# A change to a kernel

A Trainium2 kernel in raw Bass. Each change is traced through the code before it is run; then its result is given, and at the end why.

## The inputs

The reference program's inputs, by name, type and shape:

~~~text
L0_attn_x: float32 [32, 256, 128]
L0_attn_Wq: float32 [128, 128]
L0_attn_bq: float32 [128]
L0_attn_Wk: float32 [128, 128]
L0_attn_bk: float32 [128]
L0_attn_Wv: float32 [128, 128]
L0_attn_bv: float32 [128]
L0_attn_Wo: float32 [128, 128]
L0_attn_bo: float32 [128]
L0_attn_prior_lambda: float32 []
L0_ffn_gate_w: float32 [12, 128]
L0_ffn_expert_bias: float32 [12]
L0_ffn_w1: float32 [8, 256, 128]
L0_ffn_w2: float32 [8, 128, 256]
~~~

## The kernel

This version passes the check below. Parts that the changes do not touch are left out, as marked.

~~~python
from contextlib import ExitStack
import concourse.bass as bass
from concourse import mybir
F32 = mybir.dt.float32
F32R = mybir.dt.float32r
BF16 = mybir.dt.bfloat16
I32 = mybir.dt.int32
ALU = mybir.AluOpType
ACT = mybir.ActivationFunctionType
AX = mybir.AxisListType
P = 128
def wait(eng, sem, value):
    if not (isinstance(value, int) and value <= 0):
        eng.wait_ge(sem, value)
# ... lines 15 to 21 left out
def build(nc, x, wq, bq, wk, bk, wv, bv, wo, bo, lam, gate, ebias, w1, w2, ident, tri, prior, out, reach):
# ... lines 23 to 30 left out
    KT = L // P
# ... lines 32 to 34 left out
    SEG = ((0, 8), (8, 8), (16, 16), (32, 16), (48, 16), (0, 16), (16, 16), (32, 16), (48, 8), (56, 8))
    NSEG = len(SEG)
    HALF = 5
    TS = max(n for _, n in SEG)
    GS = 256
    groups = [(2 * n * P + FE * (GS - 1)) // GS for _, n in SEG]
    NG = max(groups)
    SLOTS = NG * GS
    FAR = float(8 * SLOTS)
    MAGIC = float(2 ** 23)
    WE = 1024
    RX, RY = 6, 4
    reach += reach % 2
    WIDE = 32 + 2 * reach
    assert reach <= L // 2 - 32
    def through(counts):
        total = [0]
        for c in counts:
            total.append(total[-1] + c)
        return total
    G0 = through(groups)
# ... lines 56 to 65 stand in the diff
        return sum(32 * SEG[i][1] for i in range(q % 2, q + 1, 2))
    assert D == P and FE * 256 == w1.shape[1] and KT == 2 and G * J == H and E == 12 and FE == 8
    sizes = sorted(set(groups))
    xg_all = {(n, i): nc.dram_tensor(f"xg{n}_{i}", (n * GS, 2 * D), BF16).ap() for n in sizes for i in range(2)}
    yg_all = {(n, i): nc.dram_tensor(f"yg{n}_{i}", (n * GS + 16, D), F32).ap() for n in sizes for i in range(2)}
    kq_kept = nc.dram_tensor("kq_kept", (P, 4, L), BF16).ap()
    xg = [xg_all[n, q % 2] for q, n in enumerate(groups)]
    yg = [yg_all[n, q % 2] for q, n in enumerate(groups)]
    with ExitStack() as ctx:
        def sb(name, shape, dt=F32):
            return ctx.enter_context(nc.sbuf_tensor(name, shape, dt))
        def sem(name):
            return ctx.enter_context(nc.semaphore(name))
        x_all = sb("x_all", [P, TILES * D])
# ... lines 80 to 97 left out
        meanvar = sb("meanvar", [P, TS, 2])
# ... lines 99 to 120 left out
        z_gain = sb("z_gain", [P, TS])
        z_scale = sb("z_scale", [P, 2, TS])
        z_bias = sb("z_bias", [P, 2, TS])
# ... lines 124 to 139 left out
        x_cols = sb("x_cols", [P, RX, 2, GS], BF16)
# ... lines 141 to 182 left out
        o_lo = sb("o_lo", [P, L], BF16)
        bo_parts = sb("bo_parts", [P, D], BF16)
        three_rows = sb("three_rows", [P, P], BF16)
        banks = ctx.enter_context(nc.psum_tensor("banks", [P, 8, 512], F32))
        x_in = [sem(f"x_in{s}") for s in range(HALF)]
        consts_in, w1_in, w2_in, gate_in, attn_in = (
            sem("consts_in"), sem("w1_in"), sem("w2_in"), sem("gate_in"), sem("attn_in"))
        zero_in = {k: sem(f"zero_in{k[0]}_{k[1]}") for k in xg_all}
        out_stored = sem("out_stored")
        pool_set, dve_set, pool_split, ffn_ready, tri_ready, attn_ready, attn_pool_ready = (
            sem("pool_set"), sem("dve_set"), sem("pool_split"), sem("ffn_ready"), sem("tri_ready"), sem("attn_ready"),
            sem("attn_pool_ready"))
        waits_met = sem("waits_met")
# ... lines 196 to 202 stand in the diff
        cols_in = [sem(f"cols_in{i}") for i in range(RX)]
        y_out = [sem(f"y_out{i}") for i in range(RY)]
        gathered = [sem(f"gathered{t}") for t in range(TS)]
        kq_in = [sem(f"kq_in{i}") for i in range(2)]
        kq_out = sem("kq_out")
        combined = sem("combined")
        A = {n: sem(f"a_{n}") for n in (
            "stats_done var_ready rstd_ready rstd_step norm_step xn_ready xn_turned xt_hi_ready xt_ready "
            "kq_done kq_hi_ready kq_ready v_done v_ready "
            "raw_done max_done max_step cols_ready cols_turned shift_ready "
            "st_done exp_done pv_done ot_ready ot_turned rden_step o_ready "
            "on_turned o_hi_ready o_ready2 proj_done x_added").split()}
        def tile_cols(t, n=1):
            return x_all[:, bass.ds(t * D, n * D)]
        block = ctx.enter_context(nc.Block())
        @block.sync
        def _(sp):
            x_tiles = x.rearrange("(n p) d -> p n d", p=P)
            xv = x_all[:].rearrange("p (n d) -> p n d", d=D)
            def load_x(q):
                t0, nt = SEG[q]
# ... lines 224 to 250 left out
            def load_cols(q, g):
# ... lines 252 to 254 left out
                wait(sp, C["up_done"], n + 1 - RX)
                sp.dma_start_transpose(x_cols[:, n % RX], xg[q][g * GS:(g + 1) * GS, :]).then_inc(cols_in[n % RX], 16)
            def store_y(q, g):
                n = G0[q] + g
                if g == 0 and q >= 2:
                    used = max((i for i in range(q) if groups[i] == groups[q] and i % 2 == q % 2), default=-1)
                    wait(sp, combined, T0[used + 1])
                wait(sp, C["y_ready"], n + 1)
                rows = yg[q][g * GS:(g + 1) * GS, :]
                sp.dma_start(rows.rearrange("(j p) d -> p j d", p=P), y_rows[:, n % RY]).then_inc(y_out[n % RY], 16)
            def store_out(q):
                t0, nt = SEG[q]
                sp.wait_ge(combined, T0[q + 1])
# ... lines 268 to 277 stand in the diff
                sp.wait_ge(A["kq_hi_ready"], b + 1)
                sp.wait_ge(A["kq_ready"], b + 1)
                wait(sp, kq_in[(b - 1) % 2], 96 * ((b - 1) // 2 + 1))
                for part, rows in enumerate((kq_hi, kq_lo)):
                    sp.dma_start(kq_kept[:, 2 * part:2 * part + 2, :], rows[:]).then_inc(kq_out, 16)
            def operand_rows(b):
                sp.wait_ge(kq_out, 32 * (b + 1))
                wait(sp, A["st_done"], 16 * (b - 1))
                for dst, which, parts in ((k_op, 1, (0, 0, 1)), (q_in, 0, (0, 1, 0))):
                    for r in range(3):
                        sp.dma_start(
                            dst[r::4, b % 2, :, :],
                            kq_kept[:, 2 * parts[r] + which, :].rearrange("(g i) c -> i g c", g=G)).then_inc(kq_in[b % 2], 16)
            experts(0)
            experts(1)
            load_x(3)
            clear(sizes[1], 0)
            load_x(4)
            clear(sizes[1], 1)
            keep_rows(0)
# ... lines 298 to 310 stand in the diff
            experts(9)
            store_out(7)
            store_out(8)
            store_out(9)
            sp.wait_ge(out_stored, 16 * (NSEG - HALF))
        U, Y, GR, TF = (0, 1), (2, 3), 4, 7
        ST, MX, PV, M = (0, 1, 4), (2, 3), 5, (6, 7)
        RK = 256
        @block.tensor
        def _(pe):
            def turn_tokens(q, k):
                m = K0[q] + k
                wait(pe, R["xn_ready"], m + 1)
# ... lines 324 to 336 left out
            def count_ranks(q):
                nt = SEG[q][1]
# ... lines 339 to 347 left out
            def route(q):
                nk = SEG[q][1] // 4
# ... lines 350 to 355 left out
            def load_owners(q, g):
                n = min(8, groups[q] - g)
                return nc.values_load_multi_w_load_instructions(
                    owner[0:1, q % 4, g:g + n], engines=[pe.engine], min_val=0, max_val=(FE - 1) * WE,
                    skip_runtime_bounds_check_because="owner is min(FE - 1) times WE")[1]
            def up(q, g, e):
                n = G0[q] + g
                pe.wait_ge(cols_in[n % RX], 16 * (n // RX + 1))
                wait(pe, C["hi_ready"], n - 1)
                hi, lo = x_cols[:, n % RX, 0, :], x_cols[:, n % RX, 1, :]
# ... lines 366 to 388 left out
            def experts(q, nxt=None):
                held = {}
                ng = groups[q]
                nk = SEG[nxt][1] // 4 if nxt else 0
                pe.wait_ge(R["owners_ready"], q + 1)
                f = 8 + 2 * nk if nk else 0
                for g in range(max(ng + 2, f + 4 if nk else 0)):
                    if g == 0:
                        held.update(zip(range(8), load_owners(q, 0)))
                    if g < ng:
                        up(q, g, held[g])
                    if g % 8 == 7 and g + 1 < ng:
                        held.update(zip(range(g + 1, g + 9), load_owners(q, g + 1)))
                    if 2 <= g < ng + 2:
                        down(q, g - 2, held.pop(g - 2))
                    if 8 <= g < f and g % 2 == 0:
                        turn_tokens(nxt, (g - 8) // 2)
                    if 9 <= g < f and g % 2 == 1:
                        gate_logits(nxt, (g - 9) // 2)
                    if nk and g == f + 3:
                        count_ranks(nxt)
# ... lines 410 to 415 left out
            def banks_back(q, nxt=None):
                pe.wait_ge(C["hi_ready"], G0[q + 1])
                pe.wait_ge(C["y_ready"], G0[q + 1])
                if nxt:
                    pe.wait_ge(R["xtf_ready"], K0[nxt + 1])
                    pe.wait_ge(R["ranks_read"], nxt + 1)
# ... lines 422 to 426 left out
            experts(0)
            experts(1, 2)
# ... lines 429 to 446 left out
            def raw_half(par, v, k):
                gp, qt, j = v // 8, v % 8 // 4, v % 4
                r, g = 32 * j, 2 * gp + k
                return pe.matmul(banks[:, MX[v % 2], bass.ts(k, L)],
                                 q_in[r:r + 32, par, g, bass.ts(qt, P)], k_op[r:r + 32, par, g, :],
                                 start=k == 0, stop=True, skip_group_check=True)
            def score_half(b, par, u, k):
                gp, kt, j = u // 8, u % 8 // 4, u % 4
                r, g = 32 * j, 2 * gp + k
                return pe.matmul(banks[:, ST[(16 * b + u) % 3], bass.ts(k, L)], k_op[r:r + 32, par, g, bass.ts(kt, P)],
                                 q_op[r:r + 32, g, :], start=k == 0, stop=True, skip_group_check=True)
            def four_scores(b, par, u, rb, rpar, v):
                if rb is not None:
                    pe.wait_ge(kq_in[rpar], 96 * (rb // 2 + 1))
                if b is not None:
                    wait(pe, A["shift_ready"], 2 * b + u // 8 + 1)
                for k in range(2):
                    for i in range(2):
                        if b is not None:
                            if k == 0:
                                wait(pe, A["exp_done"], 16 * b + u + i - 2)
                            score_half(b, par, u + i, k)
                        if rb is not None:
# ... lines 470 to 472 left out
            def add_band(bank, tile, r):
                i = 4 * tile + r
                c0, c1 = max(0, 32 * i - reach), min(L, 32 * i + 32 + reach)
                first = c0 - 32 * i + reach
                return pe.matmul(banks[32 * r:32 * r + 32, bank, :].rearrange("p (k c) -> p k c", k=2)[:, :, c0:c1],
                                 thirds[:], bc(band_parts[:, first:first + c1 - c0], 1, 2),
# ... lines 479 to 489 left out
            def weighted(b, par, w):
# ... lines 491 to 497 left out
                for j in range(J):
                    mm = pe.matmul(banks[32 * j:32 * j + 32, PV, bass.ts(k, L)],
                                   v_op[:, par, kt, J * (2 * gp + k) + j, :],
# ... lines 501 to 503 left out
            def turn_cols(b, par, gp):
# ... lines 505 to 511 left out
            def turn(b, par, ahead=True, main=True, behind=True):
                nxt = 1 - par
                for s in range(8):
                    rb, rpar, v = (b, par, 2 * s + 10) if s < 3 else (b + 1, nxt, 2 * s - 6)
                    raws = main if s < 3 else ahead
                    four_scores(b if main else None, par, 2 * s, rb if raws else None, rpar, v)
                    if raws:
                        prior_to_raws(v)
                    if main:
                        prior_to_scores(b, 2 * s)
                    if s == 0:
                        if behind:
                            weighted(b - 1, nxt, 6)
                    if s == 1:
                        if behind:
                            weighted(b - 1, nxt, 7)
                        if ahead:
# ... lines 529 to 536 left out
                    if s == 2:
                        if main:
                            weighted(b, par, 0)
                        if b + 2 < NBATCH:
                            turn_tokens_of(b + 2)
                    if s == 3:
                        if main:
                            weighted(b, par, 1)
                            wait(pe, A["v_ready"], min(b + 2, NBATCH))
                            turn_cols(b, par, 1)
                        if b + 2 < NBATCH:
                            project(b + 2)
                    if s == 4:
                        if main:
                            weighted(b, par, 2)
                        if behind:
                            wait(pe, A["ot_ready"], 2 * b)
                            wait(pe, A["o_ready2"], b - 1)
                            wait(pe, A["shift_ready"], 2 * b + 2 if main else 2 * b)
# ... lines 556 to 563 left out
                    if s == 5:
                        if main:
                            weighted(b, par, 3)
                        if behind:
# ... lines 568 to 571 left out
                    if s == 6:
                        if main:
                            weighted(b, par, 4)
                        if behind:
# ... lines 576 to 583 left out
                    if s == 7:
                        if ahead:
# ... lines 586 to 588 left out
                            turn_cols(b + 1, nxt, 0)
                        if main:
                            weighted(b, par, 5)
            turn_tokens_of(0)
            project(0)
            turn(-1, 1, main=False, behind=False)
            turn(0, 0, behind=False)
            for b in range(1, NBATCH - 1):
                if b in PHASES:
                    q, nxt = PHASES[b]
                    banks_left(b)
                    experts(q, nxt)
                    banks_back(q, nxt)
                turn(b, b % 2)
            turn(NBATCH - 1, 1, ahead=False)
            turn(NBATCH, 0, ahead=False, main=False)
            route(9)
            experts(8)
            experts(9)
        @block.scalar
        def _(act):
            def token_cols(q, k):
                m = K0[q] + k
                wait(act, R["xn_turned"], m + 1)
                wait(act, R["gate_done"], m - 1)
                act.activation(xt_f[:, k % 2, :], banks[:, TF, :], ACT.Copy).then_inc(R["xtf_ready"], 1)
            def weigh(q):
                wait(act, R["gap_ready"], q + 1)
                wait(act, R["weights_ready"], q)
                nt = SEG[q][1]
                act.activation(tanh_gap[:, 0:nt], gap[:, 0:nt], ACT.Tanh, scale=0.5).then_inc(R["tanh_ready"], 1)
            def route(q):
# ... lines 621 to 626 stand in the diff
                wait(act, C["lo_ready"], n - 2)
                act.activation(h_f[:, n % 3, :], banks[:, U[n % 2], :], ACT.Silu)
                wait(act, C["down_done"], n - 3)
                act.activation(h_hi[:, n % 4, :], banks[:, U[n % 2], :], ACT.Silu).then_inc(C["hi_ready"], 1)
            def take_y(q, g):
                n = G0[q] + g
                wait(act, C["down_done"], n + 1)
# ... lines 634 to 646 stand in the diff
                        token_cols(nxt, (g - 8) // 2)
                    if nk and g == f + 3:
# ... lines 649 to 655 stand in the diff
                wait(act, A["xn_turned"], b + 1)
                wait(act, A["v_done"], b)
                act.activation(a_xt_hi[:], banks[:, M[0], 0:L], ACT.Copy).then_inc(A["xt_hi_ready"], 1)
            def high_part(b):
                wait(act, A["kq_done"], b + 1)
                wait(act, kq_out, 32 * b)
                for which in range(2):
# ... lines 663 to 669 stand in the diff
                        wait(act, A["ot_turned"], 2 * b - 2)
                        act.activation(ot_sb[:, 2:4, :].rearrange("p g c -> p (g c)"),
                                       banks[:, PV, :], ACT.Copy).then_inc(A["ot_ready"], 1)
                    if s == 6 and main:
                        wait(act, A["pv_done"], 8 * b + 4)
                        wait(act, A["ot_turned"], 2 * b)
                        act.activation(ot_sb[:, 0:2, :].rearrange("p g c -> p (g c)"),
                                       banks[:, PV, :], ACT.Copy).then_inc(A["ot_ready"], 1)
                    for u in (2 * s, 2 * s + 1):
                        if main:
                            q = u // 4
                            wait(act, A["st_done"], 16 * b + u + 1)
# ... lines 682 to 687 stand in the diff
                        high_part(b + 2)
                    if s == 5 and behind:
                        wait(act, A["on_turned"], b)
                        wait(act, A["proj_done"], b - 1)
# ... lines 692 to 707 stand in the diff
            pool.memset(zeros[:], 0.0)
            pool.memset(scan0[:], 0.0)
            pool.memset(scan1[:], 0.0)
            pool.memset(scan2[:], 0.0)
            pool.memset(base[:], FAR)
            pool.memset(ones_h[:], 1.0)
            pool.iota(first_slot[:], pattern=[[GS, NG]], base=0, channel_multiplier=0,
                      allow_small_or_imprecise_dtypes=True)
            pool.iota(rank[:], pattern=[[-1, E]], base=E, channel_multiplier=0,
                      allow_small_or_imprecise_dtypes=True).then_inc(pool_set, 1)
            pool.memset(neg_half[:], -0.5)
            pool.memset(q_in[:], 0.0).then_inc(pool_set, 1)
            def token_root(q, h):
                pool.wait_ge(R["aggr_done"], H0[q] + h + 1)
                half = slice(8 * h, 8 * h + 8)
                pool.tensor_scalar(var_eps[:, half], meanvar[:, half, 1], EPS, 1.0, ALU.add,
                                   ALU.mult).then_inc(R["eps_added"], 1)
# ... lines 725 to 727 left out
            def token_roots(q):
                for h in range(SEG[q][1] // 8):
                    token_root(q, h)
            def pace(paced, c):
                if paced:
                    pool.wait_ge(paced[0], paced[1 + c])
            def scatter_rows(q, t0, t1, paced=None):
                if t0 == 0:
                    pool.wait_ge(R["split_done"], K0[q + 1])
                    pool.wait_ge(R["slots_ready"], q + 1)
                    pool.wait_ge(zero_in[groups[q], q % 2], 32)
                    if q >= 2:
                        pool.wait_ge(C["up_done"], G0[q - 1])
                for t in range(t0, t1):
                    for c in range(2):
                        pace(paced, c)
                        pool.indirect_dma_start(
# ... lines 745 to 753 stand in the diff
                        pool.wait_ge(y_out[r], 16 * ((G0[q + 1] - r + RY - 1) // RY))
                wait(pool, combined, T0[q] + t1 - TS)
                for t in range(t0, t1):
                    for c in range(2):
                        pace(paced, c)
                        i = (T0[q] + t) % TS
                        pool.indirect_dma_start(
                            y_back[:, i, c, :], None, yg[q],
                            bass.IndirectOffsetOnAxis(slots[:, q % 4, c, t:t + 1], 0)).then_inc(gathered[i], 16)
            def attention_constants():
                n = [0]
                def done(ins):
                    n[0] += 1
                    ins.then_inc(pool_split, 1)
                    pool.wait_ge(pool_split, n[0])
                def split(hi, lo, src):
                    done(pool.tensor_copy(hi, src))
                    return pool.tensor_tensor(lo, src, hi, ALU.subtract)
# ... lines 772 to 776 left out
                split(wq_hi[:], wq_lo[:], wq_s[:])
                split(wk_hi[:], wk_lo[:], wstage[:, 1, :])
                split(wv_hi[:], wv_lo[:], wstage[:, 2, :])
                split(wo_hi[:], wo_lo[:], wstage[:, 3, :]).then_inc(attn_pool_ready, 1)
            def root(S, b, n, ve, rs, mv):
                wait(pool, S["var_ready"], b + 1)
                alone(pool, waits_met)
                pool.tensor_scalar(ve[:], mv[:, :, 1], EPS, 1.0, ALU.add, ALU.mult).then_inc(S["rstd_step"], 1)
# ... lines 785 to 787 left out
            def norm_apply(S, b, tile0, n, mv, rs, dst):
                wait(pool, S["var_ready"], b + 1)
                wait(pool, S["xn_turned"], b)
                pool.tensor_tensor(dst[:], tile_cols(tile0, n).rearrange("p (t d) -> p t d", d=D),
                                   bc(mv[:, :, 0], 2, D), ALU.subtract).then_inc(S["norm_step"], 1)
                wait(pool, S["norm_step"], b + 1)
                wait(pool, S["rstd_ready"], b + 1)
                pool.tensor_tensor(dst[:], dst[:], bc(rs[:], 2, D), ALU.mult).then_inc(S["xn_ready"], 1)
# ... lines 796 to 798 left out
            def spread(rows, q, t0, t1, b, steps, first=0):
                n = 2 * (t1 - t0)
                normed = b + (first > 5)
                for t in range(t0, t1):
                    at = [first + (2 * (t - t0) + c) * steps // n for c in range(2)]
                    if normed * 8 + 6 <= b * 8 + at[0] and normed + 3 < NBATCH:
                        batch_norm(normed + 3)
                        normed += 1
                    same = at[0] == at[1]
                    counts = [16 * b + 2 * at[0] + (1 if same else 2), 16 * b + 2 * at[1] + 2]
                    rows(q, t, t + 1, (A["st_done"], *counts))
                if normed * 8 + 6 <= b * 8 + first + steps and normed + 3 < NBATCH:
                    batch_norm(normed + 3)
            def beside_block(rows, q, t0, t1, block, done="y_ready", root=True):
                n = 2 * (t1 - t0)
                ng = groups[block]
                halves = list(range(SEG[block + 1][1] // 8)) if root else []
                for i, t in enumerate(range(t0, t1)):
                    after = [1 + (2 * i + c) * ng // n for c in range(2)]
                    while halves and after[1] > 1 + 3 * halves[0]:
                        token_root(block + 1, halves.pop(0))
                    rows(q, t, t + 1, (C[done], G0[block] + after[0], G0[block] + after[1]))
            def norm_turns(b0, b1):
                for b in range(b0, b1):
                    batch_norm(b + 3)
            token_roots(0)
            scatter_rows(0, 0, 2)
            token_roots(1)
            scatter_rows(0, 2, 8)
            scatter_rows(1, 0, 8)
# ... lines 829 to 851 stand in the diff
            token_roots(9)
            beside_block(scatter_rows, 9, 0, 8, 8, "hi_ready", False)
            beside_block(gather_rows, 7, 12, 16, 9, "hi_ready", False)
            beside_block(gather_rows, 8, 0, 8, 9, "hi_ready", False)
            gather_rows(9, 0, 8)
        @block.vector
        def _(dve):
            def norm_stats(S, b, tile0, n, st, mv):
                q = next(i for i in range(HALF) if SEG[i][0] + SEG[i][1] > tile0)
                dve.wait_ge(combined, T0[q] + tile0 + n - SEG[q][0])
                wait(dve, S["stats_done"], b)
                for t in range(n):
                    i = dve.bn_stats(st[:, t, :], tile_cols(tile0 + t))
# ... lines 865 to 876 left out
            def token_stats(q, k):
                t0 = SEG[q][0]
                if k == 0 and q < HALF:
                    dve.wait_ge(x_in[q], 16)
                if k == 0 and q >= HALF:
                    dve.wait_ge(A["x_added"], (t0 + SEG[q][1]) // KT)
                for t in range(4 * k, 4 * k + 4):
                    i = dve.bn_stats(stats[:, t, :], tile_cols(t0 + t))
                i.then_inc(R["stats_done"], 1)
            def token_moments(q, h):
                dve.wait_ge(R["stats_done"], K0[q] + 2 * h + 2)
                wait(dve, R["xn_ready"], K0[q])
                for t in range(8 * h, 8 * h + 8):
                    i = dve.bn_aggr(meanvar[:, t, :], stats[:, t, :])
                i.then_inc(R["aggr_done"], 1)
            def token_norm(q, k, c):
                dve.wait_ge(R["rstd_done"], H0[q] + k // 2 + 1)
                wait(dve, R["xn_turned"], K0[q])
                for t in range(4 * k + 2 * c, 4 * k + 2 * c + 2):
                    i = dve.tensor_scalar(xn[:, t, :], tile_cols(SEG[q][0] + t), meanvar[:, t, 0:1],
                                          rstd[:, t:t + 1], ALU.subtract, ALU.mult)
                if c == 1:
                    i.then_inc(R["xn_ready"], 1)
            def token_parts(q, k):
# ... lines 901 to 907 left out
                dve.tensor_tensor(xs[:, q % 2, four, D:2 * D], xn[:, four, :], xs[:, q % 2, four, 0:D],
                                  ALU.subtract).then_inc(R["split_done"], 1)
            def first_choice(q):
                nt = SEG[q][1]
# ... lines 912 to 916 left out
                link(dve.tensor_tensor(ranked[:, 0:nt], eq[:, 0:nt], bc(rank[:], 1, nt), ALU.mult))
                link(dve.tensor_reduce(first0[:, 0:nt], ranked[:, 0:nt], AX.X, ALU.max))
                link(dve.tensor_tensor(hot0[:, 0:nt], bc(rank[:], 1, nt), bc(first0[:, 0:nt], 2, E), ALU.is_equal))
            def second_choice(q):
                nt = SEG[q][1]
                link(dve.scalar_tensor_tensor(masked[:, 0:nt], hot0[:, 0:nt], LOWEST, logits[:, 0:nt], ALU.mult, ALU.add))
                link(dve.tensor_reduce(top1[:, 0:nt], masked[:, 0:nt], AX.X, ALU.max))
                wait(dve, R["tanh_ready"], q)
                dve.tensor_tensor(gap[:, 0:nt], top0[:, 0:nt], top1[:, 0:nt], ALU.subtract).then_inc(R["gap_ready"], 1)
                link(dve.tensor_tensor(eq[:, 0:nt], masked[:, 0:nt], bc(top1[:, 0:nt], 2, E), ALU.is_equal))
                link(dve.tensor_tensor(ranked[:, 0:nt], eq[:, 0:nt], bc(rank[:], 1, nt), ALU.mult))
# ... lines 928 to 930 left out
                dve.tensor_tensor(chosen[:, 0:nt * E].rearrange("p (t e) -> p t e", e=E), hot0[:, 0:nt], hot1[:, 0:nt],
                                  ALU.add).then_inc(R["chosen_ready"], 1)
            def weights(q):
                nt = SEG[q][1]
                dve.wait_ge(R["tanh_ready"], q + 1)
                dve.tensor_scalar(wts[:, q % 4, 0, 0:nt], tanh_gap[:, 0:nt], 0.25, 0.25, ALU.mult, ALU.add)
                dve.tensor_scalar(wts[:, q % 4, 1, 0:nt], tanh_gap[:, 0:nt], -0.25, 0.25, ALU.mult,
                                  ALU.add).then_inc(R["weights_ready"], 1)
                dve.wait_ge(R["weights_ready"], q + 1)
                dve.scalar_tensor_tensor(z0[:, 0:nt], first0[:, 0:nt], float(E - FE), wts[:, q % 4, 0, 0:nt], ALU.is_le, ALU.mult)
                link(dve.scalar_tensor_tensor(z1[:, 0:nt], first1[:, 0:nt], float(E - FE), wts[:, q % 4, 1, 0:nt],
                                              ALU.is_le, ALU.mult))
                link(dve.tensor_tensor(w_zero[:, 0:nt], z0[:, 0:nt], z1[:, 0:nt], ALU.add))
# ... lines 944 to 950 stand in the diff
                counts = banks[:, GR, RK + nt * E:RK + nt * E + FE]
                link(dve.tensor_scalar(n_shift[:], counts, 1.0 / GS, (GS - 1.0) / GS - 0.5 + 0.5 / GS,
                                       ALU.mult, ALU.add))
                link(dve.tensor_scalar(n_round[:], n_shift[:], MAGIC, None, ALU.add))
                link(dve.tensor_scalar(scan0[:, 4:], n_round[:], -MAGIC, float(GS), ALU.add, ALU.mult))
                link(dve.tensor_tensor(scan1[:, 4:], scan0[:, 4:], scan0[:, 3:3 + FE], ALU.add))
                link(dve.tensor_tensor(scan2[:, 4:], scan1[:, 4:], scan1[:, 2:2 + FE], ALU.add))
                link(dve.tensor_tensor(ends[:], scan2[:, 4:], scan2[:, 0:FE], ALU.add))
                dve.tensor_tensor(past[:], bc(first_slot[0:1, :], 2, FE), bc(ends[0:1, :], 1, NG), ALU.is_ge)
                link(dve.tensor_tensor(base[:, 0:FE], ends[:], scan0[:, 4:], ALU.subtract))
            def token_slots(q):
                link(dve.tensor_reduce(owner_f[:], past[:], AX.X, ALU.add))
                dve.tensor_scalar(owner[:, q % 4, 0:NG], owner_f[:], FE - 1.0, float(WE), ALU.min,
                                  ALU.mult).then_inc(R["owners_ready"], 1)
                nt = SEG[q][1]
# ... lines 966 to 968 left out
                dve.tensor_tensor(pick0[:, 0:nt], slot_e[:, 0:nt], hot0[:, 0:nt], ALU.mult)
                link(dve.tensor_tensor(pick1[:, 0:nt], slot_e[:, 0:nt], hot1[:, 0:nt], ALU.mult))
# ... lines 971 to 973 left out
                dve.tensor_scalar(slots[:, q % 4, 1, 0:nt], slot1[:, 0:nt], float(groups[q] * GS), None,
                                  ALU.min).then_inc(R["slots_ready"], 1)
            def route(q):
                nk = SEG[q][1] // 4
# ... lines 978 to 990 left out
            def combine(q, t):
                n = T0[q] + t
                dve.wait_ge(gathered[n % TS], 32 * (n // TS + 1))
                dve.wait_ge(R["zero_added"], T0[q + 1])
                xt = tile_cols(SEG[q][0] + t)
                link(dve.scalar_tensor_tensor(xt, y_back[:, n % TS, 0, :], wts[:, q % 4, 0, t:t + 1], xt,
                                              ALU.mult, ALU.add))
                dve.scalar_tensor_tensor(xt, y_back[:, n % TS, 1, :], wts[:, q % 4, 1, t:t + 1], xt,
                                         ALU.mult, ALU.add).then_inc(combined, 1)
            def low_part(q, g):
# ... lines 1001 to 1003 left out
                dve.tensor_tensor(h_lo[:, n % 4, :], h_f[:, n % 3, :], h_hi[:, n % 4, :],
                                  ALU.subtract).then_inc(C["lo_ready"], 1)
            def experts(q, nxt=None):
                ng = groups[q]
                nk = SEG[nxt][1] // 4 if nxt else 0
                f = 8 + 2 * nk if nk else 0
                for g in range(max(ng, f + 6 if nk else 0)):
                    if g < ng:
                        low_part(q, g)
                    if g in (0, 1, 3, 4) and g - (g > 2) < nk:
                        token_stats(nxt, g - (g > 2))
                    if g in (2, 5) and g // 5 < nk // 2:
                        token_moments(nxt, g // 5)
                    if 5 <= g < 5 + 2 * nk:
                        token_norm(nxt, (g - 5) // 2, (g - 5) % 2)
                    if 7 <= g < f - 1 and g % 2 == 1:
                        token_parts(nxt, (g - 7) // 2)
                    if nk and g == f:
                        first_choice(nxt)
                    if nk and g == f + 1:
                        second_choice(nxt)
                    if nk and g == f + 4:
                        weights(nxt)
                        expert_bases(nxt)
                    if nk and g == f + 5:
                        token_slots(nxt)
                    if q == 8 and g < 12:
                        combine(7, g)
                if q == 3:
                    for t in range(4, 8):
                        combine(2, t)
# ... lines 1035 to 1040 left out
            def first_weights():
                dve.wait_ge(w1_in, 16)
                done(dve.tensor_copy(wv4[:, :, 0:256], w1_f))
                dve.tensor_tensor(wv4[:, :, 256:512], w1_f, wv4[:, :, 0:256],
                                  ALU.subtract).then_inc(ffn_ready, 1)
            def second_weights():
                dve.wait_ge(w2_in, 16)
                done(dve.tensor_copy(wv4[:, :, 512:768], w2_f))
                dve.tensor_tensor(wv4[:, :, 768:1024], w2_f, wv4[:, :, 512:768],
                                  ALU.subtract).then_inc(ffn_ready, 1)
                dve.wait_ge(attn_in, 192)
                dve.tensor_scalar(wq_s[:], wstage[:, 0, :], QSCALE, None, ALU.mult).then_inc(dve_set, 1)
                n[0] += 1
            def attention_constants():
                dve.tensor_scalar(bias_col[:, 0:1], bias_col[:, 0:1], QSCALE, None, ALU.mult)
# ... lines 1056 to 1065 left out
                done(dve.tensor_tensor(bo_b[:], bo_b[:], bo_parts[:], ALU.subtract))
                dve.tensor_copy(bo_parts[32:33, :], bo_b[32:33, :])
                done(dve.tensor_copy(bo_parts[64:65, :], bo_b[64:65, :]))
                dve.tensor_tensor(bo_parts[64:65, :], bo_b[64:65, :], bo_parts[64:65, :], ALU.subtract)
                done(dve.tensor_scalar(band[:], band[:], lam_b[0:96, 0:1], None, ALU.mult))
                done(dve.tensor_copy(band_parts[:], band[:]))
                done(dve.tensor_tensor(band[:], band[:], band_parts[:], ALU.subtract))
                dve.tensor_copy(band_parts[32:64, :], band[32:64, :])
                done(dve.tensor_copy(band_parts[64:96, :], band[64:96, :]))
                dve.tensor_tensor(band_parts[64:96, :], band[64:96, :], band_parts[64:96, :],
                                  ALU.subtract).then_inc(attn_ready, 1)
# ... lines 1077 to 1085 left out
            experts(0)
            attention_constants()
            experts(1, 2)
# ... lines 1089 to 1098 left out
            def columns(b, gp):
# ... lines 1100 to 1104 left out
                dve.tensor_scalar(hi, rm, -1.0, None, ALU.mult).then_inc(A["max_step"], 1)
                wait(dve, A["max_step"], 2 * b + gp + 1)
                dve.scalar_tensor_tensor(lo, rm, -1.0, hi, ALU.mult, ALU.subtract).then_inc(A["cols_ready"], 1)
            def merge(b, par, gp):
                wait(dve, A["cols_turned"], 2 * b + gp + 1)
                dve.wait_ge(kq_in[par], 96 * (b // 2 + 1))
                wait(dve, A["st_done"], 16 * b - 8 + 8 * gp)
                two = slice(2 * gp, 2 * gp + 2)
                dve.tensor_tensor(q_op[:, two, :].rearrange("p g c -> p (g c)"),
                                  banks[:, M[1], :].bitcast(BF16)[:, 0:2 * L],
                                  q_in[:, par, two, :].rearrange("p g c -> p (g c)"), ALU.add).then_inc(A["shift_ready"], 1)
            def token_low(b):
                wait(dve, A["xt_hi_ready"], b + 1)
                dve.tensor_tensor(a_xt_lo[:], banks[:, M[0], 0:L], a_xt_hi[:], ALU.subtract).then_inc(A["xt_ready"], 1)
            def low_part_of(b):
                wait(dve, A["kq_hi_ready"], b + 1)
                for which in range(2):
                    i = dve.scalar_tensor_tensor(kq_lo[:, which, :], banks[:, M[0], bass.ts(which, L)],
                                                 bias_col[:, which:which + 1], kq_hi[:, which, :], ALU.add, ALU.subtract)
                i.then_inc(A["kq_ready"], 1)
            def turn(b, par, ahead=True, main=True, behind=True):
                nxt = 1 - par
                q, t0, t1 = ADDS.get(b, (0, 0, 0))
                for s in range(8):
                    rb, v = (b, 2 * s + 10) if s < 3 else (b + 1, 2 * s - 6)
                    raws = main if s < 3 else ahead
                    if s == 6 and behind:
                        wait(dve, A["o_hi_ready"], b)
                        wait(dve, A["proj_done"], b - 1)
                        dve.tensor_tensor(o_lo[:], banks[:, M[1], 0:L], o_hi[:],
                                          ALU.subtract).then_inc(A["o_ready2"], 1)
# ... lines 1136 to 1138 left out
                    if s == 3 and main:
                        merge(b, par, 1)
                    if s == 7 and ahead:
                        merge(b + 1, nxt, 0)
                    if s == 2 and main:
# ... lines 1144 to 1148 left out
                    if s == 1 and ahead:
                        wait(dve, A["v_done"], b + 2)
                        dve.tensor_tensor(v_op[:, nxt, :, :, 0:HD],
# ... lines 1152 to 1154 left out
                    if s == 4 and behind:
# ... lines 1156 to 1160 left out
                        dve.tensor_tensor(o_n[:].rearrange("p q (h d) -> p q h d", d=HD), ov[:, :, :, 0:HD],
                                          bc(rden[:], 3, HD), ALU.mult).then_inc(A["o_ready"], 1)
                    if s == 5 and b + 3 < NBATCH:
                        batch_stats(b + 3)
                    if s == 6 and ahead:
                        columns(b + 1, 0)
                    if s == 7 and behind:
                        wait(dve, A["proj_done"], b)
                        wait(dve, A["x_added"], b - 1)
                        xt = tile_cols(KT * (b - 1), KT)
                        dve.tensor_tensor(xt, banks[:, M[0], 0:KT * D], xt,
                                          ALU.add).then_inc(A["x_added"], 1)
                    for t in range(t0, t1):
                        if s == (4 if main else 2) + (t - t0) // (2 if t1 - t0 > 4 else 1):
# ... lines 1175 to 1183 left out
            turn(-1, 1, main=False, behind=False)
            turn(0, 0, behind=False)
            for b in range(1, NBATCH - 1):
                if b in PHASES:
                    experts(*PHASES[b])
                turn(b, b % 2)
            turn(NBATCH - 1, 1, ahead=False)
            turn(NBATCH, 0, ahead=False, main=False)
            route(9)
            experts(8)
            experts(9)
            for t in range(12, 16):
                combine(7, t)
            for t in range(SEG[8][1]):
                combine(8, t)
            for t in range(SEG[9][1]):
# ... lines 1200 to 1239 left out
~~~

## The check

Each version is built for the chip and then run in the instruction-level simulator with its race detector on. The run must end, and the outputs must be finite and agree with the reference within bounds. A version can fail by a data race, a semaphore race, a deadlock, NaN or inf, wrong values, a read of memory that it has not written, or a refusal by the build. The simulator fills memory that was never written with NaN and refuses most reads of bytes that still belong to an earlier tile.

## Change 1, to the kernel above

~~~diff
--- before.py
+++ after.py
@@ -56,10 +56,10 @@
     T0 = through(n for _, n in SEG)
     K0 = through(n // 4 for _, n in SEG)
     H0 = through(n // 8 for _, n in SEG)
-    PHASES = {4: (2, 3), 7: (3, 4), 11: (4, 5), 17: (5, 6), 25: (6, 7), 29: (7, 8)}
+    PHASES = {4: (2, 3), 7: (3, 4), 12: (4, 5), 18: (5, 6), 25: (6, 7), 29: (7, 8)}
     ADDS = {-1: (0, 4, 8), 0: (1, 0, 2), 1: (1, 2, 6), 2: (1, 6, 8), 4: (2, 0, 4), 7: (2, 8, 12), 8: (2, 12, 16),
             29: (6, 0, 8), 30: (6, 8, 16)}
-    for first, q in ((11, 3), (17, 4), (23, 5)):
+    for first, q in ((12, 3), (18, 4), (24, 5)):
         for i in range(4):
             ADDS[first + i] = (q, 4 * i, 4 * i + 4)
     def landed(q):
@@ -196,7 +196,7 @@
         R = {n: sem(f"r_{n}") for n in (
             "stats_done aggr_done eps_added rstd_done xn_ready xn_turned xtf_ready gate_done hi_done split_done "
             "step gap_ready tanh_ready weights_ready chosen_ready ranked_done ranks_read "
-            "owners_ready slots_ready zero_added").split()}
+            "owners_ready slots_ready zero_ready zero_added").split()}
         C = {n: sem(f"c_{n}") for n in (
             "up_done hi_ready lo_ready down_done y_ready").split()}
         scattered = [sem(f"scattered{i}") for i in range(2)]
@@ -268,10 +268,12 @@
                 sp.dma_start(out_tiles[:, t0:t0 + nt, :], xv[:, t0:t0 + nt, :]).then_inc(out_stored, 16)
             out_tiles = out.rearrange("(n p) d -> p n d", p=P)
             AHEAD = RX + 3
-            def experts(q, begun=0):
+            def experts(q, begun=0, b=None):
                 for g in range(groups[q] + AHEAD):
                     if begun <= g < groups[q]:
                         load_cols(q, g)
+                    if b is not None and g == AHEAD + 3:
+                        operand_rows(b)
                     if g >= AHEAD:
                         store_y(q, g - AHEAD)
             def keep_rows(b):
@@ -298,13 +300,14 @@
             operand_rows(0)
             for b in range(-1, NBATCH - 2):
                 if b in PHASES:
-                    experts(PHASES[b][0], RX)
+                    experts(PHASES[b][0], RX, b + 1)
                 keep_rows(b + 2)
                 if b + 1 in PHASES:
                     for g in range(RX):
                         load_cols(PHASES[b + 1][0], g)
-                operand_rows(b + 2)
-                if b == 27:
+                else:
+                    operand_rows(b + 2)
+                if b == 28:
                     store_out(5)
             store_out(6)
             experts(8)
@@ -621,6 +624,11 @@
                 for k in range(SEG[q][1] // 4):
                     token_cols(q, k)
                 weigh(q)
+            def add_zero_expert(q, t):
+                wait(act, R["zero_ready"], q + 1)
+                xt = tile_cols(SEG[q][0] + t)
+                act.activation(xt, xt, ACT.Identity, bias=z_bias[:, q % 2, t:t + 1],
+                               scale=z_scale[:, q % 2, t:t + 1]).then_inc(R["zero_added"], 1)
             def silu(q, g):
                 n = G0[q] + g
                 wait(act, C["up_done"], n + 1)
@@ -634,13 +642,16 @@
                 wait(act, y_out[n % RY], 16 * (n // RY))
                 act.activation(y_rows[:, n % RY].rearrange("p j d -> p (j d)"), banks[:, Y[n % 2], 0:GS],
                                ACT.Copy).then_inc(C["y_ready"], 1)
-            def experts(q, nxt=None):
+            def experts(q, nxt=None, zero=()):
                 ng = groups[q]
                 nk = SEG[nxt][1] // 4 if nxt else 0
                 f = 8 + 2 * nk if nk else 0
                 for g in range(max(ng + 2, f + 4 if nk else 0)):
                     if g < ng:
                         silu(q, g)
+                    if 4 <= g:
+                        for i in zero[2 * (g - 4):2 * (g - 4) + 2]:
+                            add_zero_expert(*i)
                     if 2 <= g < ng + 2:
                         take_y(q, g - 2)
                     if 8 <= g < f and g % 2 == 0:
@@ -649,7 +660,7 @@
                         weigh(nxt)
             route(0)
             route(1)
-            experts(0)
+            experts(0, None, [(q, t) for q in range(2) for t in range(8)])
             experts(1, 2)
             act.wait_ge(attn_ready, 1)
             def token_cols_of(b):
@@ -663,7 +674,7 @@
                     i = act.activation(kq_hi[:, which, :], banks[:, M[0], bass.ts(which, L)], ACT.Identity,
                                        bias=bias_col[:, which:which + 1])
                 i.then_inc(A["kq_hi_ready"], 1)
-            def turn(b, par, ahead=True, main=True, behind=True):
+            def turn(b, par, ahead=True, main=True, behind=True, zero=0):
                 for s in range(8):
                     if s == 2 and behind:
                         wait(act, A["pv_done"], 8 * b)
@@ -682,6 +693,9 @@
                             wait(act, A["pv_done"], 8 * b + 2 * q - 2)
                             act.activation(probs[:, q % 2, u % 4, :], banks[:, ST[(16 * b + u) % 3], :],
                                            ACT.Exp).then_inc(A["exp_done"], 1)
+                    if zero:
+                        for c in range(SEG[zero][1] // 8):
+                            add_zero_expert(zero, s * (SEG[zero][1] // 8) + c)
                     if s == 2 and b + 2 < NBATCH:
                         token_cols_of(b + 2)
                     if s == 3 and b + 2 < NBATCH:
@@ -692,16 +706,16 @@
                         act.activation(o_hi[:], banks[:, M[1], 0:L], ACT.Copy).then_inc(A["o_hi_ready"], 1)
             token_cols_of(0)
             high_part(0)
-            turn(-1, 1, main=False, behind=False)
+            turn(-1, 1, main=False, behind=False, zero=2)
             turn(0, 0, behind=False)
             for b in range(1, NBATCH - 1):
                 if b in PHASES:
                     experts(*PHASES[b])
-                turn(b, b % 2)
+                turn(b, b % 2, zero=PHASES[b][1] if b in PHASES else 0)
             turn(NBATCH - 1, 1, ahead=False)
             turn(NBATCH, 0, ahead=False, main=False)
             route(9)
-            experts(8)
+            experts(8, None, [(9, t) for t in range(8)])
             experts(9)
         @block.gpsimd
         def _(pool):
@@ -745,9 +759,6 @@
                             xg[q], bass.IndirectOffsetOnAxis(slots[:, q % 4, c, t:t + 1], 0),
                             xs[:, q % 2, t, :], None, bounds_check=groups[q] * GS - 1,
                             oob_is_err=False).then_inc(scattered[q % 2], 16)
-                    xt = tile_cols(SEG[q][0] + t)
-                    pool.tensor_scalar(xt, xt, z_scale[:, q % 2, t:t + 1], z_bias[:, q % 2, t:t + 1], ALU.mult,
-                                       ALU.subtract).then_inc(R["zero_added"], 1)
             def gather_rows(q, t0, t1, paced=None):
                 if t0 == 0:
                     for r in range(RY):
@@ -829,23 +840,27 @@
             attention_constants()
             beside_block(gather_rows, 0, 0, 8, 1)
             norm_turns(-3, 0)
-            spread(gather_rows, 1, 0, 8, 0, 16)
-            spread(scatter_rows, 2, 0, 16, 2, 16)
+            spread(gather_rows, 1, 0, 8, 0, 11)
+            spread(scatter_rows, 2, 0, 16, 1, 18, 3)
+            norm_turns(3, 4)
             token_roots(3)
             spread(gather_rows, 2, 0, 4, 4, 4)
-            spread(scatter_rows, 3, 0, 16, 4, 20, 4)
+            spread(scatter_rows, 3, 0, 16, 4, 17, 4)
+            norm_turns(6, 7)
             beside_block(gather_rows, 2, 4, 16, 3)
             spread(scatter_rows, 4, 0, 16, 7, 32)
+            norm_turns(11, 12)
             beside_block(gather_rows, 3, 0, 12, 4)
-            spread(gather_rows, 3, 12, 16, 11, 8)
-            spread(scatter_rows, 5, 0, 16, 12, 32)
-            norm_turns(16, 17)
+            spread(gather_rows, 3, 12, 16, 12, 8)
+            spread(scatter_rows, 5, 0, 16, 13, 32)
+            norm_turns(17, 18)
             beside_block(gather_rows, 4, 0, 12, 5)
-            spread(gather_rows, 4, 12, 16, 17, 8)
-            spread(scatter_rows, 6, 0, 16, 18, 32)
-            spread(gather_rows, 5, 0, 12, 22, 24)
-            beside_block(gather_rows, 5, 12, 16, 6)
-            spread(scatter_rows, 7, 0, 16, 25, 32)
+            spread(gather_rows, 4, 12, 16, 18, 8)
+            spread(scatter_rows, 6, 0, 16, 19, 32)
+            spread(gather_rows, 5, 0, 8, 23, 16)
+            beside_block(gather_rows, 5, 8, 16, 6)
+            spread(scatter_rows, 7, 0, 16, 25, 28)
+            norm_turns(28, 29)
             beside_block(gather_rows, 6, 0, 16, 7)
             spread(scatter_rows, 8, 0, 8, 29, 8)
             spread(gather_rows, 7, 0, 12, 30, 16)
@@ -944,7 +959,8 @@
                 wait(dve, R["zero_added"], T0[max(q - 1, 0)])
                 link(dve.tensor_tensor(z_gain[:, 0:nt], w_zero[:, 0:nt], rstd[:, 0:nt], ALU.mult))
                 dve.tensor_scalar(z_scale[:, q % 2, 0:nt], z_gain[:, 0:nt], 1.0, None, ALU.add)
-                dve.tensor_tensor(z_bias[:, q % 2, 0:nt], z_gain[:, 0:nt], meanvar[:, 0:nt, 0], ALU.mult)
+                dve.scalar_tensor_tensor(z_bias[:, q % 2, 0:nt], z_gain[:, 0:nt], -1.0, meanvar[:, 0:nt, 0], ALU.mult,
+                                         ALU.mult).then_inc(R["zero_ready"], 1)
             def expert_bases(q):
                 nt = SEG[q][1]
                 dve.wait_ge(R["ranked_done"], q + 1)
~~~

### Trace

1. Hunks, in order.
 - PHASES: 11→12, 17→18. ADDS starts for q=3,4,5 become 12, 18, 24.
 - New semaphore `zero_ready`.
 - SP: `experts` takes `b` and runs `operand_rows(b)` at `g == AHEAD + 3`. The loop skips `operand_rows(b + 2)` when `b + 1 in PHASES`. `store_out(5)` moves to b=28.
 - ACT: new `add_zero_expert`, called in `experts(0)`, in `turn(..., zero=)` and in `experts(8)`.
 - Pool: the zero-expert `tensor_scalar` leaves `scatter_rows`. The spread/norm schedule is rewritten.
 - DVE: `z_bias` is negated and increments `zero_ready`.

2. Sizes. A segment of 8 tiles gives (2048+2040)//256 = 15 groups, one of 16 tiles gives (4096+2040)//256 = 23. T0 = 0,8,16,32,48,64,80,96,112,120,128. The loop bounds and batch numbering (64 tiles, KT=2) give NBATCH=32.

3. Values. The old form was x*z_scale − gain*mean. The new one is `scale*x + bias` with bias = gain·(−1)·mean, so the sign is right. The Trainium skill's ScalarE page allows scale and bias as per-partition pointer operands, and all operands are fp32 SBUF. `scalar_tensor_tensor` has an immediate scalar and two SBUF tensors, starting at partition 0. Legal.

4. Who orders the reads of z_scale and z_bias? DVE writes z_gain under `link`, then z_scale, then z_bias, which increments `zero_ready`. VectorE is a strict FIFO with a drain between ops, so z_scale completes before z_bias does. ACT waits for q+1. For reuse of half q%2, `wait(dve, R["zero_added"], T0[max(q - 1, 0)])` covers every add through q−2.

5. Does ACT add zeros in segment order, as those counts need?
 - q=0,1: the list has 16 entries, consumed two per g from g=4 to g=11, and the loop runs to 16.
 - q=2 in turn −1; q=3,4,5,6,7,8 in turns 4,7,12,18,25,29; q=9 in experts(8), done at g=7.
 - Per turn: 8 values of s times SEG//8, which is 16 or 8 tiles. Totals match T0 each time.

6. Could a DVE wait on `zero_added` come before the ACT work? weights(2) in experts(1,2) needs 8: ACT experts(0). weights(3) at b=4 needs 16: same. weights(4) at 7 needs 32: turn −1. weights(5) at 12 needs 48: turn 4. weights(6) at 18 needs 64: turn 7. weights(7) at 25 needs 80: turn 12. weights(8) at 29 needs 96: turn 18. weights(9) needs 112: turn 25. Combines: q=2 at turn 4 needs 32; q=3 at 12 needs 48; q=4 at 18 needs 64; q=5 at 24 needs 80; q=6 at 29 needs 96; q=7 needs 112; q=8 needs 120; q=9 needs 128. All are produced earlier on ACT, and the ACT adds wait only on a `zero_ready` issued by the preceding DVE block.

7. x tile races. token_stats and token_norm read x on DVE before the z ops. Combine waits for `zero_added` T0[q+1]. norm_stats waits for `combined`. Pool's norm_apply read of a tile precedes xn_ready, projection and x_added, which token_stats waits on before q≥5 is routed. The scatter reads xs, not x, so removing Pool's add leaves no reader unordered.

8. x_added needs: q=5 at 12 needs 8, has 11. q=6 at 18 needs 16, has 17. q=7 at 25 needs 24, has 24. q=8 at 29 needs 28, has 28. Satisfied.

9. norm_stats waits for `combined`, incremented on its own engine. Does any wait come too early? Batch 16 at turn 13 s=5 needs 34; turn 12 s=4..7 gives 36. Batch 18 at turn 15 needs 38; turn 13 gives 40. Batch 24 at turn 21 needs 50; turn 18 gives 52. Batches 4,5,6,7 at turns 1–4 need 10,12,14,16: turns 0,1,1,2. Batch 10 at turn 7: tiles 20,21 come from `combine(2, t)` in experts(3). No self-wait.

10. Pool norms, each batch once? Opening norm_turns: 0,1,2. Gather 1 (steps 11): tile 5 has at=6, so 3. Scatter 2 (first 3, steps 18): at≥6 gives 4, at≥14 gives 5; the end test 30 <= 29 fails, so norm_turns(3,4) gives 6. Gather 2: none (38 > 36). Scatter 3: 7, 8; 54 <= 53 fails; norm_turns gives 9. Scatter 4: 10,11,12,13 (the last at at=30), then 14. Gather 3: 15. Scatter 5: 16–19, then 20. Gather 4: 21. Scatter 6: 22–25. Gather 5 (8 tiles, 16 steps): 26, 27; 206 <= 200 fails. Scatter 7 (28 steps): 28,29,30; 230 <= 228 fails; norm_turns gives 31. Exactly 0..31, each before PE's turn that consumes it.

11. Scatters against SP's `load_cols`. Scatter 2's last count is 16+2·20+2=58, turn 3; loaded at loop 3. Scatter 3: 64+42=106, turn 6; loop 6. Scatter 4 ends turn 10, loaded at 11. Scatter 5 turn 16, at 17. Scatter 6 turn 22, at 24. Scatter 7: 400+54+2=456, turn 28, at 28. SP already waits there for kq of the same turn, and that PE turn has its operands from loop 27. No cycle.

12. Gathers against combines. Gather 1 tiles 0,1 use steps 0–2 of turn 0; combined at s=4 and s=5. Tiles 6,7 reach step 10, used in turn 2. Gather 5 tiles 0..7 run in turns 23–24: tiles 0–3 are paced in turn 23, combined in 24; tiles 4–7 in 25; tiles 8..16 beside block 6, combined in 26 and 27. Slot waits for gather 5 need q=4 combined, done in turn 21.

13. beside_block for gather 5, 8 tiles: after[1] = 2 and 5 for i=0,1, against thresholds 1 and 4, so both token roots of q=7 are issued. The first pace, y_ready +2, needs ACT only to g=3, and DVE needs root 1 at g=9. No cycle.

14. Deferred operand_rows. Loop b=11 skips 13; `experts(4, RX, 13)` at b=12 issues it at g=12, below 23+9. Its waits are kq_out 32·14 (keep_rows(13) ran in loop 11) and st_done 16·12, turn 11. PE first reads it in turn 12, after its experts. keep_rows(14) follows and waits on kq_in of 13, now issued. Last case: loop 29 issues 30, then `operand_rows(31)`. Each index appears once.

15. yg reuse: store_y(7) at 29 waits for combined 80, turn 27; store_y(5) at 18 for 48, turn 15. store_out(5) at loop 28 waits for 80, met in turn 27, with operand_rows(29) already out. store_out(6) comes after the last operand rows. None blocks.

16. `batch_norm` is not fully printed; the arguments and counts of `landed` and `batch_norm` are unchanged. No SBUF is added, and one more semaphore is taken.

17. Weighing. No fault was met. The riskiest access is ACT's in-place write of x tiles, closed by `wait(act, R["zero_ready"], q + 1)` before it and `dve.wait_ge(R["zero_added"], T0[q + 1])` after it. The schedule shift closes by the counts in steps 9 to 14. The forecast is a pass.

Verdict before the run: it passes the check (chance of passing: 87 in 100).

### Result

The version passed the check. It also gave the right result on a Trainium2 chip.

## Why change 1 passed

A near version deadlocked:

~~~text
DeadlockException: Deadlock detected!
simulate(): machine quiescent with 6 timeline(s) still parked — deadlock:
  Core 0: PE is stuck at I-23735 (EventSemaphore, just before kernel.py:440): a_xn_ready (Sem186) is 31 and must be >= 32. Everything found on this core that adds to it has run; PL I-32746 (TensorTensor, kernel.py:806) is the last in program order.
  Core 0: DVE is stuck at I-37949 (TensorTensor, kernel.py:1133): a_xt_hi_ready (Sem188) is 31 and must be >= 32. ACT I-30257 (Activation, kernel.py:669) would add 1, but comes 1 instruction after I-30256, where ACT is stuck.
[cut]
~~~

From that version to this one:

~~~diff
--- before.py
+++ after.py
@@ -861,4 +861,5 @@
             beside_block(gather_rows, 5, 8, 16, 6)
             spread(scatter_rows, 7, 0, 16, 25, 28)
+            norm_turns(28, 29)
             beside_block(gather_rows, 6, 0, 16, 7)
             spread(scatter_rows, 8, 0, 8, 29, 8)
~~~

`batch_norm` must run once for each of the batches 0 to 31. `spread` decides from its step range how many it issues, and the shifted paces change those counts.

The place that the near version breaks is `spread(scatter_rows, 7, 0, 16, 25, 28)`. With b=25, `normed` starts at 25, and batches 28, 29 and 30 are issued when `at[0]` reaches 6, 14 and 22. The closing test then asks 28*8+6 = 230 <= 25*8+28 = 228, which is false. Batch 31 is left to `norm_turns(28, 29)`.

No later line could supply it: the next spreads start at b=29 and b=30, where `normed + 3 < NBATCH` fails.

The near version lacks exactly that line. Its message says `a_xn_ready` is 31 and must be >= 32, and that everything adding to it has run. PE therefore stays at the wait for batch 31, likely in `turn_tokens_of(31)`. DVE waits for `a_xt_hi_ready` 32 from an activation behind the stuck ACT, likely in `token_cols_of(31)`, which waits on `xn_turned`.

The rule comes from the code and the message: a counted wait needs every increment to be issued.

The trace in hindsight. The forecast was right. Step 10 decided it: its recount gives each batch 0 to 31 once, and its "230 <= 228 fails; norm_turns gives 31" is exactly what the near version breaks. Step 12 has a false phrase, "tiles 8..16 beside block 6": the loop gathers 8 to 15, which leaves its conclusion standing. Step 13 calls y_ready +2 the first pace: the first is +1, and +2 is the second and the last before root 1, so its conclusion stands too. Step 17 names the x tiles as the riskiest access; the near run shows that a missing norm also hangs the kernel. Step 10 asserts, without counting, that each norm comes before its PE turn; the pass settles that. Step 16 rests on left-out lines of `batch_norm`, and step 2 takes NBATCH=32 from lines not printed; the message's 32 agrees. The chip result leaves no open doubt about the ACT rewrite's values.

To carry over. When a change moves or shortens paced loops that also issue counted work on the side, recount every issue over the whole schedule, closing test included, against the last count that a consumer waits for.
